# A change to a kernel

A Trainium2 kernel in raw Bass. Each change is traced through the code before it is run; then its result is given, and at the end why.

## The inputs

The reference program's inputs, by name, type and shape:

~~~text
x: float32 [32, 64, 128]
ctx_1024: float32 [32, 64, 128]
fside_BxSx3_0: float32 [32, 64, 3]
L0_attn_gain: float32 []
L0_attn_w_q: float32 [128, 128]
L0_attn_w_k: float32 [128, 128]
L0_attn_w_v: float32 [128, 128]
L0_attn_w_o: float32 [128, 128]
L0_xattn_Wq: float32 [128, 128]
L0_xattn_bq: float32 [128]
L0_xattn_Wk: float32 [128, 128]
L0_xattn_bk: float32 [128]
L0_xattn_Wv: float32 [128, 128]
L0_xattn_bv: float32 [128]
L0_xattn_Wo: float32 [128, 128]
L0_xattn_bo: float32 [128]
L0_ffn_w_gate: int32 [384, 128]
L0_ffn_w_up: int32 [384, 128]
L0_ffn_w_down: int32 [128, 384]
L1_attn_w_q: float32 [128, 128]
L1_attn_s_q: float32 []
L1_attn_b_q: float32 [128]
L1_attn_w_k: float32 [128, 128]
L1_attn_s_k: float32 []
L1_attn_b_k: float32 [128]
L1_attn_w_v: float32 [128, 128]
L1_attn_s_v: float32 []
L1_attn_b_v: float32 [128]
L1_attn_w_o: float32 [128, 128]
L1_attn_s_o: float32 []
L1_attn_b_o: float32 [128]
L1_xattn_Wq: float32 [128, 128]
L1_xattn_bq: float32 [128]
L1_xattn_Wk: float32 [128, 128]
L1_xattn_bk: float32 [128]
L1_xattn_Wv: float32 [128, 128]
L1_xattn_bv: float32 [128]
L1_xattn_Wo: float32 [128, 128]
L1_xattn_bo: float32 [128]
L1_xattn_P: float32 [16, 16]
L1_ffn_w_gate: float32 [384, 128]
L1_ffn_w_up: float32 [384, 128]
L1_ffn_w_down: float32 [128, 384]
L2_attn_w_attn: float32 [128, 384]
L2_attn_w_proj: float32 [128, 128]
L2_xattn_ln_m_g: float32 [128]
L2_xattn_ln_m_b: float32 [128]
L2_xattn_ln_l_g: float32 [128]
L2_xattn_ln_l_b: float32 [128]
L2_xattn_Wq: float32 [128, 1024]
L2_xattn_Wkv: float32 [128, 2048]
L2_xattn_Wout: float32 [1024, 128]
L2_ffn_base_w: float32 [128, 128]
L2_ffn_base_b: float32 [128]
L2_ffn_lora_A: float32 [8, 128, 16]
L2_ffn_lora_B: float32 [8, 16, 128]
L2_ffn_router_w: float32 [8, 128]
L2_ffn_router_b: float32 [8]
L3_attn_Wq: float32 [128, 128]
L3_attn_Wk: float32 [128, 128]
L3_attn_Wv: float32 [128, 128]
L3_attn_conv_q: float32 [128, 4]
L3_attn_conv_k: float32 [128, 4]
L3_attn_conv_v: float32 [128, 4]
L3_attn_Wb: float32 [128, 4]
L3_attn_fir_s: float32 [128, 3]
L3_attn_fir_m: float32 [128, 15]
L3_attn_fir_l: float32 [128, 64]
L3_attn_gW1: float32 [2688, 256]
L3_attn_gb1: float32 [256]
L3_attn_gW2: float32 [256, 20]
L3_attn_gb2: float32 [20]
L3_attn_log_tau: float32 [4]
L3_attn_eps_logit: float32 [4, 5]
L3_attn_norm_w: float32 [32]
L3_attn_Wo: float32 [128, 128]
L3_xattn_Wq: float32 [128, 128]
L3_xattn_bq: float32 [128]
L3_xattn_Wk: float32 [128, 128]
L3_xattn_bk: float32 [128]
L3_xattn_Wv: float32 [128, 128]
L3_xattn_bv: float32 [128]
L3_xattn_Wo: float32 [128, 128]
L3_xattn_bo: float32 [128]
L3_ffn_router_w: float32 [128, 8]
L3_ffn_w1: float32 [8, 128, 128]
L3_ffn_w2: float32 [8, 128, 128]
L3_ffn_shared_gate_up: float32 [128, 256]
L3_ffn_shared_down: float32 [128, 128]
L3_ffn_shared_gate_w: float32 [128, 1]
~~~

## The kernel

This version passes the check below. Parts that the changes do not touch are left out, as marked.

~~~python
from contextlib import ExitStack
import numpy as np
import concourse.bass as bass
from concourse import mybir
ALU = mybir.AluOpType
ACT = mybir.ActivationFunctionType
AX = mybir.AxisListType.X
F32 = mybir.dt.float32
I32 = mybir.dt.int32
P = 128
SEQ = 64
B = 32
NTOK = B * SEQ
NT = NTOK // P
NS = 2
TS = 2
ST = TS * P
SQ = ST // SEQ
NITER = NT // (NS * TS)
H, HD = 16, 8
GR = 4
# ... lines 22 to 31 left out
def constants():
# ... lines 33 to 43 left out
    c["low1"] = (i32 == j32 + 1) & (i32 % 2 == 1)
    c["first_half"] = ((i // 32) % 2 == 0)
    c["ident32"] = (i % 32 == np.arange(32)[None, :])
# ... lines 47 to 52 stand in the diff
    c["sin_sel"] = np.pad(np.where(rows == d % 4, np.where(d < 4, -1.0, 1.0), 0.0), ((0, P - 8), (0, 0)))
    c["cos_sel"] = np.pad((rows - 4 == d % 4) * 1.0, ((0, P - 8), (0, 0)))
    k = np.arange(156)[None, :]
# ... lines 56 to 65 left out
    at, n = {}, 0
    for name, w in widths:
        at[name] = (n, w)
# ... lines 69 to 71 left out
A_W = [("L0a_gain", 1)] + [(f"L0x_{n}", w) for n, w in (("Wq", P), ("Wk", P), ("Wv", P), ("Wo", P), ("bq", 1),
# ... lines 73 to 75 left out
      [(f"L1x_{n}", w) for n, w in (("Wq", P), ("Wk", P), ("Wv", P), ("Wo", P), ("bq", 1), ("bk", 1), ("bv", 1),
       ("bo", P), ("P", H))]
RAW_W = [("L0a_w", 4 * P), ("L1f_w", 9 * P)]
# ... lines 79 to 90 stand in the diff
CW, NCW = offsets(C_W)
class Line:
    def __init__(self, sem, label, known):
        self.sem, self.label, self.known, self.made, self.n = sem, label, known, {}, 0
    def up(self, name=None):
        self.n += 1
        if name:
            assert name not in self.made, name
            self.made[name] = self.n
        return self.sem, 1
    def at(self, name):
        return self.sem, self.known.get((self.label, name), 1)
    def now(self):
        return self.sem, self.n
class Stream:
    def __init__(self, sems, label, known):
        self.pe, self.act, self.dve, self.pool = (Line(s, (label, n), known) for n, s in enumerate(sems))
# ... lines 108 to 110 left out
def bc(ap, axis, n):
    u = ap.unsqueeze(axis)
    shape = list(u.shape)
    shape[axis] = n
    return u.to_broadcast(shape)
def take_turns(programs):
    left = list(programs)
    steps = 0
    while left:
        for p in list(left):
            if next(p, "end") == "end":
# ... lines 122 to 128 stand in the diff
            return es.enter_context(nc.sbuf_tensor(name, shape, dt))
        def sem(name):
            return es.enter_context(nc.semaphore(name))
        X = sb("X", [P, NT, P])
        CT = sb("CT", [P, NTOK])
        CN = sb("CN", [P, NTOK])
# ... lines 135 to 144 stand in the diff
        MASKS = sb("MASKS", [P, 24])
        SM = sb("SM", [P, 64])
        PR5 = sb("PR5", [P, 44])
        PS = [es.enter_context(nc.psum_tensor(f"PS{s}", [P, 4, 512], F32)) for s in range(NS)]
        T, A, V, G, S = nc.tensor, nc.scalar, nc.vector, nc.gpsimd, nc.sync
        engine_names = ("pe", "act", "dve", "pool")
        main = Stream([sem(f"{e}_main") for e in engine_names], "main", known)
        streams = [Stream([sem(f"{e}_stream{s}") for e in engine_names], s, known)
                   for s in range(NS)]
        for s, st in enumerate(streams):
# ... lines 155 to 172 left out
        th = sb("th", [P, NT, 4])
# ... lines 174 to 178 left out
        def cc(name):
            o, w = CONST[name]
            return CC[:, o:o + w]
        def wa(name):
            o, w = AW[name]
            return WA[:, o:o + w]
        def wc(name):
            o, w = CW[name]
            return WC[:, o:o + w]
        ident = cc("ident")
        flat = AR[:, :, :].rearrange("p s n -> p (s n)")
        raw = flat[:, 0:NRAW]
        intw = flat[:, NRAW:NRAW + 9 * P].bitcast(I32)
        ctok = flat[:, 4096:4096 + NTOK].rearrange("p (t d) -> p t d", d=P)
        cnt = flat[:, 4096 + NTOK:4096 + 2 * NTOK].rearrange("p (t d) -> p t d", d=P)
        stat = flat[:, 8704:8704 + NSTAT]
        fs = flat[:, 14336:14336 + NT * 3].rearrange("p (t c) -> p t c", c=3)
        w4 = raw[:, 0:4 * P].rearrange("p (w d) -> p w d", d=P)
        sq4 = flat[:, 14464:14464 + 4 * P].rearrange("p (w d) -> p w d", d=P)
# ... lines 198 to 211 stand in the diff
        S.dma_start(WC[:, :], cw_d).then_inc(wc_there, 16)
        every = [main, *streams]
        names = {}
        def all_done():
            lines = [line for st in every for line in st.lines if line.n]
            for eng in (T, A, V, G, S):
                for line in lines:
                    eng.wait_ge(line.sem, line.n)
            sems = [line.sem.num for st in every for line in st.lines]
# ... lines 221 to 226 left out
        def vector_prologue():
            v, a, g = main.dve, main.act, main.pool
            V.wait_ge(ctx_there, 16)
# ... lines 230 to 232 left out
            for t in range(NT):
                V.bn_aggr(mv2[:, t, :], bn6[:, t, :]).then_inc(*v.up("ctx.var" if t == NT - 1 else None))
# ... lines 235 to 402 left out
        def scalar_norm(st, k):
            yield
            A.wait_ge(*st.pe.at(f"{k}.xt"))
            A.copy(st.xt[:, :], st.ps[:, 0, 0:ST]).then_inc(*st.act.up(f"{k}.xt"))
            yield
# ... lines 408 to 414 left out
        def scalar_values(st, k, bank):
            A.wait_ge(*st.pe.at(f"{k}.values"))
            for g in range(2):
                rows = slice(64 * g, 64 * g + 64)
# ... lines 419 to 450 left out
        def tensor_weigh(st, k, AT, line, ready):
# ... lines 452 to 455 left out
            for r in range(GR):
                T.wait_ge(*line.at(f"{ready}{r}"))
                for h in range(2):
                    for q in range(SQ):
                        o = (r * SQ + q) * P + SEQ * h
                        rows = slice(64 * (q % 2), 64 * (q % 2) + 64)
# ... lines 462 to 490 left out
        def tensor_attention(st, k, w, src, mix=False, rope=False):
# ... lines 492 to 518 left out
            else:
# ... lines 520 to 523 left out
                for q in range(SQ):
                    for r in range(GR):
                        rows = slice(32 * r, 32 * r + 32)
# ... lines 527 to 540 left out
        def scalar_attention(st, k, w, masks=None, mix=None, rope=False, scale_v=1.0):
# ... lines 542 to 545 left out
            if mix is not None:
# ... lines 547 to 551 left out
                for g in range(H):
                    if g % 8 >= 5:
                        A.activation(qp[:, :, g, :], qf.rearrange("p (q t) -> p q t", q=SQ), ACT.Copy,
                                     scale=mix[:, g:g + 1]).then_inc(*a.up(f"{k}.qp{g}"))
            else:
                km = ar[:, 2 * ST:4 * ST].rearrange("p (q h t) -> p q h t", q=SQ, h=2)
                if rope:
# ... lines 559 to 562 left out
                    for n, (dst, mask) in enumerate(((qm, "parity"), (km, "pair"))):
                        A.activation(dst[:, :, 1, :], rq[:, 0, n, :].rearrange("p (q t) -> p q t", q=SQ), ACT.Copy,
                                     scale=cc(mask)[:, 1:2]).then_inc(*a.up(f"{k}.operands" if n else None))
                else:
                    for h in range(2):
                        o = masks + 4 + 2 * h
                        A.activation(km[:, :, h, :], ps[:, 2, 0:ST].rearrange("p (q t) -> p q t", q=SQ), ACT.Identity,
                                     scale=MASKS[:, o:o + 1], bias=MASKS[:, o + 1:o + 2]).then_inc(*a.up())
# ... lines 571 to 582 left out
        def vector_attention(st, k, w, masks=None, mix=None, rope=None, scale_o=1.0):
# ... lines 584 to 634 left out
        def tensor_l0_attention(st):
# ... lines 636 to 638 left out
            vt, mm = ar[:, 1024:1024 + ST], ar[:, 2048:2560]
# ... lines 640 to 649 left out
            for q in range(SQ):
                rows = slice(SEQ * (q % 2), SEQ * (q % 2) + SEQ)
# ... lines 652 to 662 left out
            for q in range(SQ):
                rows = slice(SEQ * (q % 2), SEQ * (q % 2) + SEQ)
# ... lines 665 to 813 left out
        def vector_part_a(st, i):
# ... lines 815 to 827 left out
            V.tensor_reduce(st.sc[:, 4:5], st.xt[:, :], AX, ALU.max, apply_absolute_value=True).then_inc(*v.up())
# ... lines 829 to 840 left out
        V.memset(SM[:, :], 0.0).then_inc(*main.dve.up())
        all_done()
        with nc.Fori(0, NITER) as i:
            steps = [take_turns([part(st, i) for st in streams])
# ... lines 845 to 850 stand in the diff
        TH = [flat[:, 13312 + 1536 * n:14848 + 1536 * n].rearrange("p (k n) -> p k n", k=3) for n in range(2)]
        NC = 4
# ... lines 853 to 857 left out
        def tensor_scale(name, col, after=None):
            p, v = main.pe, main.dve
            if after:
                T.wait_ge(*v.at(f"{after}.scale"))
            T.wait_ge(*v.at(f"{name}.most"))
            T.transpose(bank[7][0:1, 0:P], col, ident).then_inc(*p.up(f"{name}.row"))
            T.wait_ge(*v.at(f"{name}.top"))
            T.matmul(bank[7][:, P:P + 1], lhsT=cc("one_row")[0:1, :], rhs=top[:, :], start=True, stop=True).then_inc(
                *p.up(f"{name}.top"))
        def vector_scale(name, dst, factor=None):
            p, v = main.pe, main.dve
            V.wait_ge(*p.at(f"{name}.row"))
            V.tensor_reduce(top[:, :], bank[7][0:1, 0:P], AX, ALU.max).then_inc(*v.up(f"{name}.top"))
# ... lines 871 to 893 left out
            tensor_scale("up", AM[:, 9:10])
# ... lines 895 to 1018 left out
        def scalar_prepare_c():
            a = main.act
            A.wait_ge(wc_there, 16)
            A.activation(PR5[:, 4:24], wc("L3a_eps"), ACT.Tanh, scale=0.5).then_inc(*a.up("paths.tanh"))
            A.activation(SM[:, 0:4], wc("L3a_tau"), ACT.Abs).then_inc(*a.up())
            A.wait_ge(*a.now())
            A.activation(SM[:, 0:4], SM[:, 0:4], ACT.Exp, scale=-1.0).then_inc(*a.up())
            A.wait_ge(*a.now())
            A.activation(SM[:, 0:4], SM[:, 0:4], ACT.Ln, bias=1.0).then_inc(*a.up("paths.log"))
        def vector_prepare_c():
            a, v, ta = main.act, main.dve, SM[:, 0:4]
            V.wait_ge(*a.at("paths.log"))
            V.scalar_tensor_tensor(ta, wc("L3a_tau"), 0.0, ta, ALU.max, ALU.add).then_inc(*v.up())
            V.tensor_scalar(PR5[:, 4:24], PR5[:, 4:24], 0.1, 0.1, ALU.mult, ALU.add).then_inc(*v.up())
            V.wait_ge(*v.now())
            V.tensor_scalar(ta, ta, 0.5, None, ALU.add).then_inc(*v.up())
            V.tensor_reduce(PR5[:, 28:32], PR5[:, 4:24].rearrange("p (h c) -> p h c", c=5), AX, ALU.add).then_inc(*v.up())
# ... lines 1036 to 1044 stand in the diff
        def tensor_l2_attention(st):
            k, ps, ar = "L2a", st.ps, st.ar
            w = wc("L2a_w")
            dst = ar[:, 1024:2048].rearrange("p (k q h t) -> p k q h t", k=2, q=SQ, h=2)
            yield from tensor_norm(st, k)
            T.wait_ge(*st.act.at(f"{k}.xt"))
# ... lines 1051 to 1058 left out
            for q in range(SQ):
                for r in range(GR):
                    rows = slice(32 * r, 32 * r + 32)
# ... lines 1062 to 1073 left out
        def scalar_l2_attention(st):
            k, ps, ar, a = "L2a", st.ps, st.ar, st.act
            lo, f = ar[:, 0:512], ar[:, 512:1024]
# ... lines 1077 to 1082 left out
            for h in range(2):
                A.activation(dst[:, 1, :, h, :], f[:, ST:2 * ST].rearrange("p (q t) -> p q t", q=SQ), ACT.Copy,
                             scale=cc("pair")[:, h:h + 1]).then_inc(*a.up(f"{k}.keys" if h else None))
# ... lines 1086 to 1091 left out
        def vector_l2_attention(st):
            k, ps, ar, v = "L2a", st.ps, st.ar, st.dve
            lo, f = ar[:, 0:512], ar[:, 512:1024]
# ... lines 1095 to 1127 left out
        def tensor_l2_cross(st):
# ... lines 1129 to 1139 left out
            for half in range(TS):
                k = f"L2x{half}"
                q0 = 2 * half
                kvt = st.kvt[:, q0:q0 + 2, :]
# ... lines 1144 to 1199 left out
        def scalar_l2_cross(st):
# ... lines 1201 to 1206 left out
            A.activation(st.kvt[:, :, SEQ:KV2], ps[:, 0, 0:ST].rearrange("p (q t) -> p q t", q=SQ), ACT.Identity,
                         scale=wc("L2x_lg"), bias=wc("L2x_lb")).then_inc(*a.up("L2x.latents"))
# ... lines 1209 to 1301 left out
                V.tensor_tensor(ties, ties, bc(cc("before").rearrange("p (e j) -> p e j", e=NE), 1, TS),
                                ALU.mult).then_inc(*v.up())
# ... lines 1304 to 1307 left out
        def tensor_l2_ffn(st):
            k, ps, ar = "L2f", st.ps, st.ar
            ws = ar[:, 0:ST].rearrange("p (j n) -> p j n", j=TS)
            wt = ar[:, ST:2 * ST]
# ... lines 1312 to 1342 left out
        def vector_l2_ffn(st):
# ... lines 1344 to 1363 left out
            V.tensor_reduce(mx, lg, AX, ALU.add).then_inc(*v.up())
# ... lines 1365 to 1369 left out
            V.tensor_tensor(lg, lg, bc(mx, 2, NE), ALU.mult).then_inc(*v.up())
# ... lines 1371 to 1381 left out
        def pool_l2_ffn(st):
            k = "L2f"
            yield from pool_norm(st, k)
            G.tensor_tensor(st.xb[:, :, :], st.x[:, :, :], bc(wc("L2f_bb"), 1, TS), ALU.add).then_inc(
# ... lines 1386 to 1403 stand in the diff
                    return ar[:, D0 + base + 256 * k:D0 + base + 256 * k + 256].rearrange("p (n k) -> p n k", k=32)
                self.gram, self.g32 = blocks(0, 1280), blocks(1, 1280)
# ... lines 1406 to 1414 left out
        def tensor_l3_attention(st):
            k, ps, sc, d = "L3a", st.ps, st.sc, Delta(st)
            p, a, v = st.pe, st.act, st.dve
            def products(name, bank, lhs, rhs, pair=0):
                for n in range(8):
                    for b, rows in enumerate(d.quarters):
                        src = d.quarters[b ^ pair]
                        m = T.matmul(ps[rows, bank, n * 32:(n + 1) * 32], lhsT=lhs[src, n, :], rhs=rhs(src, n),
                                     start=True, stop=True)
# ... lines 1424 to 1436 stand in the diff
                for j in range(TS):
                    m = T.matmul(ps[:, 2, 16 + (n * TS + j) * 4:16 + (n * TS + j) * 4 + 4],
# ... lines 1439 to 1450 stand in the diff
                        t0, t1 = j * P + 32 * b, j * P + 32 * (b ^ 1 if b % 2 == 0 else b)
                        for o, t in ((0, t0), (64, t1)):
                            T.matmul(ps[rows, h, o + j * 32:o + j * 32 + 32], lhsT=d.k_t[feats, t0:t0 + 32],
                                     rhs=d.k_t[feats, t:t + 32], start=True, stop=True)
# ... lines 1455 to 1463 left out
            T.wait_ge(*a.at(f"{k}.g32"))
            for n in range(1, 5):
# ... lines 1466 to 1471 stand in the diff
                else:
# ... lines 1473 to 1478 stand in the diff
            products(f"{k}.z", 1, d.g32, lambda src, n: d.yv[src, n, :], pair=1)
            yield
            T.wait_ge(*v.at(f"{k}.z"))
            products(f"{k}.w", 2, d.ttc, lambda src, n: d.zv[src, n, :])
            yield
            T.wait_ge(*v.at(f"{k}.w"))
            for n in range(8):
                for g in range(2):
                    rows = slice(64 * g, 64 * g + 64)
                    m = T.matmul(ps[rows, 0, n * 32:(n + 1) * 32], lhsT=d.lt[rows, n, :], rhs=d.wv[rows, n, :],
# ... lines 1489 to 1499 stand in the diff
                m = T.transpose(ps[0:80, 0, j * P:(j + 1) * P], sc[:, 320 + 80 * j:400 + 80 * j], ident)
            m.then_inc(*p.up(f"{k}.moments"))
# ... lines 1502 to 1508 stand in the diff
            m.then_inc(*p.up(f"{k}.hidden"))
            yield
# ... lines 1511 to 1523 left out
            for j in range(TS):
                m = T.matmul(ps[:, 3, ST + j * P:ST + (j + 1) * P], lhsT=st.ot[:, j * P:(j + 1) * P], rhs=wc("L3a_Wo"),
                             start=True, stop=True)
            m.then_inc(*p.up(f"{k}.out"))
            yield
# ... lines 1529 to 1557 stand in the diff
                   ps[:, :, 0:64].rearrange("p h (j k) -> p h j k", j=TS)).then_inc(*a.up(f"{k}.gc"))
            A.activation(d.g32.rearrange("p (h j) k -> p h j k", h=4),
# ... lines 1560 to 1573 stand in the diff
            yield
            A.wait_ge(*p.at(f"{k}.hidden"))
            for c in range(2):
                A.activation(d.hg[:, c * ST:(c + 1) * ST], ps[:, 1, c * ST:(c + 1) * ST], ACT.Gelu,
                             bias=wc("L3a_gb1")[:, c:c + 1]).then_inc(*a.up(f"{k}.gelu" if c else None))
# ... lines 1579 to 1584 left out
            A.square(d.sq2, d.o).then_inc(*a.up(f"{k}.mixed_squares"))
            A.wait_ge(*p.at(f"{k}.mixture_t"))
            A.copy(st.ot[:, :], ps[:, 3, 0:ST]).then_inc(*a.up(f"{k}.mixture_t"))
            yield
            yield
# ... lines 1590 to 1641 stand in the diff
                            bc(bc(cc("within"), 1, TS), 1, 4), ALU.mult).then_inc(*v.up(f"{k}.local"))
            dd8 = bc(sc[:, 48:56], 2, 32)
            V.tensor_tensor(d.pc, d.gram, bc(cc("low1"), 1, 8), ALU.mult).then_inc(*v.up())
            V.wait_ge(*v.now())
            V.tensor_tensor(d.pc, d.pc, dd8, ALU.mult).then_inc(*v.up())
            V.wait_ge(*v.now())
            V.tensor_tensor(d.tc, bc(cc("ident32"), 1, 8), d.pc, ALU.subtract).then_inc(*v.up())
# ... lines 1649 to 1660 stand in the diff
                    V.wait_ge(*v.now())
                    V.transpose(d.ttc, d.tc).then_inc(*v.up(f"{k}.inverse{n}"))
# ... lines 1663 to 1695 stand in the diff
            vector_rsqrt(v, sc[:, 112:152], raw3[:, 1, :], sc[:, 152:192])
            V.wait_ge(*v.now())
            V.tensor_tensor(stt[:, :, 3], raw3[:, 1, :], sc[:, 112:152], ALU.mult).then_inc(*v.up(f"{k}.moments"))
# ... lines 1699 to 1710 left out
            V.tensor_tensor(lg4, lg4, bc(bc(PR5[:, 0:4], 2, 5), 1, TS), ALU.mult).then_inc(*v.up())
            V.wait_ge(*v.now())
            V.tensor_reduce(mx, lh, AX, ALU.max).then_inc(*v.up())
            V.wait_ge(*v.now())
            V.tensor_tensor(lh, lh, bc(mx, 2, 5), ALU.subtract).then_inc(*v.up(f"{k}.below"))
            yield
            V.wait_ge(*a.at(f"{k}.exps"))
            V.tensor_reduce(mx, lh, AX, ALU.add).then_inc(*v.up())
# ... lines 1719 to 1727 left out
            for j in range(TS):
# ... lines 1729 to 1734 left out
                V.tensor_reduce(d.o[:, j * P:(j + 1) * P], prj.rearrange("p (c n) -> p n c", c=5), AX, ALU.add).then_inc(
# ... lines 1736 to 1738 left out
            V.tensor_reduce(mx, d.sq2.rearrange("p (n d) -> p n d", d=32), AX, ALU.add).then_inc(*v.up())
# ... lines 1740 to 1743 left out
            V.tensor_tensor(oh, oh, bc(sc[:, 112:120], 2, 32), ALU.mult).then_inc(*v.up())
            V.wait_ge(*v.now())
            V.tensor_tensor(oh, oh, bc(wc("L3a_nw"), 1, 8), ALU.mult).then_inc(*v.up(f"{k}.mixture"))
# ... lines 1747 to 1749 left out
                            ALU.add).then_inc(*v.up())
            yield
# ... lines 1752 to 1763 stand in the diff
                G.tensor_tensor(d.up[n], d.gram, bc(cc(f"up{2 ** n}"), 1, 8), ALU.mult).then_inc(*g.up(f"{k}.up{n}"))
            for _ in range(15):
                yield
        def tensor_l3_ffn(st):
# ... lines 1768 to 1770 left out
            T.wait_ge(*st.act.at(f"{k}.xt"))
# ... lines 1772 to 1817 left out
        def vector_l3_ffn(st):
# ... lines 1819 to 1826 left out
            th, hs, he, t4 = ar[:, 0:ST], ar[:, ST:2 * ST], ar[:, 1024:2048], ar[:, 2048:3072]
# ... lines 1828 to 1923 left out
def kernel(**inputs):
# ... lines 1925 to 1928 left out
    def rows(vec):
        return np.broadcast_to(np.reshape(vec, (1, -1)), (P, np.size(vec)))
    def col(vec):
        return np.reshape(vec, (P, 1))
    def chunks(a):
        return a.reshape(-1, P, a.shape[1]).transpose(1, 0, 2).reshape(P, -1)
# ... lines 1935 to 1938 left out
        return np.ascontiguousarray(np.concatenate(parts, axis=1))
    aw = {"L0a_gain": rows(t["L0_attn_gain"])}
    for n, src in (("L0x", "L0_xattn"), ("L1x", "L1_xattn"), ("L3x", "L3_xattn")):
# ... lines 1942 to 1949 left out
    raw = {"L0a_w": np.concatenate([t[f"L0_attn_w_{m}"] for m in "qkvo"], axis=1),
           "L1f_w": np.concatenate([chunks(t["L1_ffn_w_up"]), chunks(t["L1_ffn_w_gate"]), t["L1_ffn_w_down"]], axis=1)}
    intw = np.ascontiguousarray(np.concatenate(
        [t["L0_ffn_w_gate"].T, t["L0_ffn_w_up"].T, chunks(t["L0_ffn_w_down"].T)], axis=1))
    swap = np.arange(P) ^ 4
    cw = dict(aw)
# ... lines 1956 to 1961 left out
    cw["L2f_in"] = np.concatenate([t["L2_ffn_lora_A"].transpose(1, 0, 2).reshape(P, P), t["L2_ffn_router_w"].T], axis=1)
    cw["L2f_base"], cw["L2f_B"] = t["L2_ffn_base_w"].T, t["L2_ffn_lora_B"].reshape(P, P)
    cw["L2f_bb"], cw["L2f_rb"] = rows(t["L2_ffn_base_b"]), rows(t["L2_ffn_router_b"])
# ... lines 1965 to 1972 stand in the diff
    cw["L3a_gb2"], cw["L3a_tau"], cw["L3a_eps"] = rows(a3["gb2"]), rows(a3["log_tau"]), rows(a3["eps_logit"])
    cw["L3a_nw"] = rows(a3["norm_w"])
# ... lines 1975 to 1978 left out
    cw["L3f_gu"], cw["L3f_down"] = f3["shared_gate_up"], f3["shared_down"]
    arrays = {
        "in_x": t["x"].reshape(NTOK, P), "in_ctx": t["ctx_1024"].reshape(NTOK, P),
# ... lines 1982 to 1988 stand in the diff
        nc = bacc.Bacc("TRN2", target_bir_lowering=False, num_devices=1)
        aps = [nc.dram_tensor(n, a.shape, mybir.dt.from_np(a.dtype), kind="ExternalInput").ap() for n, a in arrays.items()]
        out = nc.dram_tensor("out_0", (NTOK, P), F32, kind="ExternalOutput").ap()
        known = decoder(nc, *aps, out, known)
    r = run(nc, [arrays], core_ids=[0])
    return r.results[0]["out_0"].reshape(B, SEQ, P)
~~~

## The check

Each version is built for the chip and then run in the instruction-level simulator with its race detector on. The run must end, and the outputs must be finite and agree with the reference within bounds. A version can fail by a data race, a semaphore race, a deadlock, NaN or inf, wrong values, a read of memory that it has not written, or a refusal by the build. The simulator fills memory that was never written with NaN and refuses most reads of bytes that still belong to an earlier tile.

## Change 1, to the kernel above

~~~diff
--- before.py
+++ after.py
@@ -47,6 +47,8 @@
     c["head_bias"] = np.where(i // HD == j // HD, 0.0, -1e30)
     c["parity"] = ((i // HD) % 2 == np.arange(2)[None, :])
     c["pair"] = ((i // (2 * HD)) % 2 == np.arange(2)[None, :])
+    j64 = np.arange(64)[None, :]
+    c["short_sum"] = (i % 32 == j64 % 32) & ((i // 32 == 3) == (j64 // 32 == 0))
     c["headsel"] = (i // 32 == np.arange(4)[None, :])
     d = np.arange(P) % HD
     rows = np.arange(8)[:, None]
@@ -79,12 +81,14 @@
 C_W = [("L2a_w", 3 * P), ("L2a_Wo", P), ("L2x_mg", 1), ("L2x_mb", 1), ("L2x_lg", 1), ("L2x_lb", 1),
        ("L2x_Wq", 1024), ("L2x_Wkv", 2048), ("L2x_Wo", 1024),
        ("L2f_in", P + NE), ("L2f_base", P), ("L2f_B", P), ("L2f_bb", P), ("L2f_rb", NE),
-       ("L3a_w", 3 * P), ("L3a_Wb", 4), ("L3a_conv", 12), ("L3a_fir", 82), ("L3a_gW1", 256), ("L3a_gb1", 2),
+       ("L3a_w", 3 * P), ("L3a_Wb", 4), ("L3a_cw", 12 * P), ("L3a_gW1", 256), ("L3a_gb1", 2),
        ("L3a_gW2", 40), ("L3a_gb2", 20), ("L3a_tau", 4), ("L3a_eps", 20), ("L3a_nw", 32), ("L3a_Wo", P),
        ("L3x_Wq", P), ("L3x_Wk", P), ("L3x_Wv", P), ("L3x_Wo", P), ("L3x_bq", 1), ("L3x_bk", 1), ("L3x_bv", 1),
        ("L3x_bo", P), ("L3x_Wqp", P), ("L3x_Wkp", P), ("L3x_bqp", 1), ("L3x_bkp", 1),
        ("L3f_in", NE + 1), ("L3f_w1", NE * P), ("L3f_w2", NE * P), ("L3f_gu", 2 * P), ("L3f_down", P)]
 NSTAT = 20 * 256
+FILTERS = ((3, 0), (15, 3), (64, 18))
+NFD = 82 * 32
 CONST, NCONST = offsets(CONST_W)
 AW, NAW = offsets(A_W)
 RAW, NRAW = offsets(RAW_W)
@@ -122,7 +126,7 @@
                 left.remove(p)
         steps += 1
     return steps
-def decoder(nc, x, ctx_in, coords, const_d, aw_d, raw_d, intw_d, cw_d, stat_d, out, known):
+def decoder(nc, x, ctx_in, coords, const_d, aw_d, raw_d, intw_d, cw_d, stat_d, fd_d, out, known):
     es = ExitStack()
     with es:
         def sb(name, shape, dt=F32):
@@ -135,10 +139,11 @@
         ROT = sb("ROT", [P, 2, NTOK])
         XT = ROT[:, 0, :]
         CC = sb("CC", [P, NCONST])
-        WA = sb("WA", [P, NAW])
+        PA = sb("PA", [P, NAW + 13 * P])
+        WA, FD = PA[:, 0:NAW], PA[:, 0:NFD]
+        L0A = PA[:, NAW:NAW + 4 * P].rearrange("p (w d) -> p w d", d=P)
+        L0F = PA[:, NAW + 4 * P:NAW + 13 * P].rearrange("p (w d) -> p w d", d=P)
         WC = sb("WC", [P, NCW])
-        L0A = sb("L0A", [P, 4, P])
-        L0F = sb("L0F", [P, 9, P])
         L1F = sb("L1F", [P, 9, P])
         G1S = sb("G1S", [P, 256])
         AR = sb("AR", [P, NS, ARENA])
@@ -198,14 +203,14 @@
         w9 = raw[:, 4 * P:13 * P].rearrange("p (b k) -> p b k", k=32)
         q9 = flat[:, 15104:15104 + 9 * P].rearrange("p (b k) -> p b k", k=32)
         assert NRAW + 9 * P <= 4096
-        ctx_there, cc_there, raw_there, intw_there, wa_there, fs_there, x_there, stat_there, wc_there = (
-            sem(f"{n}_there") for n in ("ctx", "const", "raw", "intw", "wa", "coords", "x", "stat", "wc"))
+        ctx_there, cc_there, raw_there, intw_there, wa_there, fs_there, x_there, stat_there, wc_there, fd_there = (
+            sem(f"{n}_there") for n in ("ctx", "const", "raw", "intw", "wa", "coords", "x", "stat", "wc", "fd"))
         out_written = sem("out_written")
         S.dma_start(ctok, ctx_in.rearrange("(t p) d -> p t d", p=P)).then_inc(ctx_there, 16)
         S.dma_start(CC[:, :], const_d).then_inc(cc_there, 16)
         S.dma_start(raw, raw_d).then_inc(raw_there, 16)
         S.dma_start(intw, intw_d).then_inc(intw_there, 16)
-        S.dma_start(WA[:, :], aw_d).then_inc(wa_there, 16)
+        S.dma_start(WA, aw_d).then_inc(wa_there, 16)
         S.dma_start(fs, coords.rearrange("(t p) c -> p t c", p=P)).then_inc(fs_there, 16)
         S.dma_start(X[:, :, :], x.rearrange("(t p) d -> p t d", p=P)).then_inc(x_there, 16)
         S.dma_start(stat, stat_d).then_inc(stat_there, 16)
@@ -845,6 +850,7 @@
                      for part in (tensor_part_a, scalar_part_a, vector_part_a, pool_part_a)]
             assert len(set(steps)) == 1, steps
             all_done()
+        S.dma_start(FD, fd_d).then_inc(fd_there, 16)
         U = flat[:, 0:6144].rearrange("p (k n) -> p k n", k=3)
         Gt = flat[:, 6144:12288].rearrange("p (k n) -> p k n", k=3)
         XQ = [flat[:, 12288 + 512 * n:12800 + 512 * n] for n in range(2)]
@@ -1036,9 +1042,15 @@
             V.wait_ge(*v.now())
             V.reciprocal(PR5[:, 0:4], ta).then_inc(*v.up())
             V.tensor_scalar(PR5[:, 24:28], PR5[:, 28:32], -1.0, 1.0, ALU.mult, ALU.add).then_inc(*v.up())
+        def pool_prepare_c():
+            G.wait_ge(wc_there, 16)
+            for n in range(3):
+                w4c = wc("L3a_cw")[:, 4 * n * P:4 * (n + 1) * P].rearrange("p (k c) -> p k c", k=4)
+                G.tensor_tensor(w4c, w4c, bc(wc("L3a_w")[:, n * P:(n + 1) * P], 1, 4), ALU.mult).then_inc(*main.pool.up())
         tensor_l1_ffn()
         scalar_l1_ffn()
         scalar_prepare_c()
+        pool_prepare_c()
         vector_l1_ffn()
         vector_prepare_c()
         all_done()
@@ -1386,18 +1398,20 @@
                 *st.pool.up(f"{k}.xb"))
             for _ in range(3):
                 yield
-        FILTERS = ((3, 0), (15, 3), (64, 18))
-        TAPS = [(tap, n) for tap in range(64) for n in range(3) if tap < FILTERS[n][0]]
         class Delta:
             def __init__(self, st):
                 ar, sc, ps, D0 = st.ar, st.sc, st.ps, 3072
-                self.s3, self.fir = ar[:, 0:768], ar[:, 768:1536]
-                self.q_t, self.k_t, self.v_t = (ar[:, k * ST:(k + 1) * ST] for k in range(3))
+                self.s3 = ar[:, 0:768]
+                self.q_t, self.k_t = (ar[:, k * ST:(k + 1) * ST] for k in range(2))
+                self.xtp = st.kvt[:, :, 0:SEQ + 3]
+                self.xts = [st.kvt[:, 2 * j:2 * j + 2, 3:SEQ + 3] for j in range(TS)]
+                self.fir = [ar[:, o:o + 512] for o in (D0 + 2560, D0 + 3072, D0 + 3584, 768)]
+                self.early_squares = ar[:, D0 + 2560:D0 + 3584]
                 self.paths = ar[:, 1536:2816].rearrange("p (j c n) -> p j c n", j=TS, c=5)
                 self.bv = ar[:, 2816:3072].rearrange("p (j n) -> p j n", j=TS)
-                self.cb = ar[:, D0:D0 + 804].rearrange("p (n t) -> p n t", t=SEQ + 3)
                 self.acc, self.th = ar[:, D0 + 804:D0 + 1572], ar[:, D0 + 1572:D0 + 2340]
                 self.vp = ar[:, D0 + 5120:D0 + 5120 + SQ * 127].rearrange("p (q t) -> p q t", q=SQ)
+                self.v_t = self.vp[:, :, 63:127]
                 self.beta, self.dd, self.br = (sc[:, o:o + 8].rearrange("p (h j) -> p h j", j=TS) for o in (8, 48, 56))
                 self.ss, self.rr = (sc[:, o:o + 16].rearrange("p (k h j) -> p k h j", k=2, j=TS) for o in (16, 32))
                 def blocks(k, base):
@@ -1424,13 +1438,17 @@
                 m.then_inc(*p.up(name))
             yield from tensor_norm(st, k)
             T.wait_ge(*a.at(f"{k}.xt"))
+            T.wait_ge(*st.pool.at(f"{k}.padded"))
             for n in range(3):
-                T.matmul(ps[:, n // 2, (n % 2) * ST:(n % 2 + 1) * ST], lhsT=wc("L3a_w")[:, n * P:(n + 1) * P],
-                         rhs=st.xt[:, :], start=True, stop=True)
-            for j in range(TS):
-                m = T.matmul(ps[:, 2, j * 4:j * 4 + 4], lhsT=st.xt[:, j * P:(j + 1) * P], rhs=wc("L3a_Wb"),
-                             start=True, stop=True)
-            m.then_inc(*p.up(f"{k}.qkv"))
+                for tap in range(4):
+                    o = (4 * n + tap) * P
+                    m = T.matmul(ps[:, n // 2, (n % 2) * ST:(n % 2 + 1) * ST], lhsT=wc("L3a_cw")[:, o:o + P],
+                                 rhs=d.xtp[:, :, tap:tap + SEQ], start=(tap == 0), stop=(tap == 3))
+                if n:
+                    m.then_inc(*p.up(f"{k}.{'qkv'[n]}"))
+            for j in range(TS):
+                m = T.matmul(ps[:, 2, j * 4:j * 4 + 4], lhsT=d.xts[j], rhs=wc("L3a_Wb"), start=True, stop=True)
+            m.then_inc(*p.up(f"{k}.beta"))
             yield
             T.wait_ge(*a.at(f"{k}.squares"))
             for n in range(2):
@@ -1439,12 +1457,30 @@
                                  lhsT=d.acc[:, n * ST + j * P:n * ST + (j + 1) * P], rhs=cc("headsel"),
                                  start=True, stop=True)
             m.then_inc(*p.up(f"{k}.norms"))
-            for j in range(TS):
-                m = T.transpose(ps[:, 3, j * P:(j + 1) * P], d.v_t[:, j * P:(j + 1) * P], ident)
+            T.wait_ge(*a.at(f"{k}.v"))
+            for j in range(TS):
+                m = T.transpose(ps[:, 3, j * P:(j + 1) * P], d.v_t[:, 2 * j:2 * j + 2, :], ident)
             m.then_inc(*p.up(f"{k}.v_tokens"))
-            yield
-            T.wait_ge(*a.at(f"{k}.path4"))
-            T.wait_ge(*v.at(f"{k}.bv"))
+            T.wait_ge(fd_there, 16)
+            T.wait_ge(*v.at(f"{k}.norms"))
+            T.wait_ge(*a.at(f"{k}.path_v"))
+            def tap_blocks(n, tap, c, o, first, last):
+                K, at = FILTERS[n]
+                for r, rows in enumerate(d.quarters):
+                    mm = T.matmul(ps[32 * c:32 * c + 32, r, o:o + ST], lhsT=FD[rows, (at + tap) * 32:(at + tap) * 32 + 32],
+                                  rhs=d.vp[rows, :, 64 - K + tap:128 - K + tap], start=first, stop=last)
+                return mm
+            for g in range(16):
+                for c in range(4):
+                    tap_blocks(2, 4 * g + c, c, 0, g == 0, g == 15)
+            for g in range(5):
+                for c in range(3):
+                    m = tap_blocks(1, 3 * g + c, c, ST, g == 0, g == 4)
+                if g < 3:
+                    tap_blocks(0, g, 3, ST, g == 0, g == 2)
+            m.then_inc(*p.up(f"{k}.fir"))
+            yield
+            T.wait_ge(*a.at(f"{k}.fir3"))
             for j in range(TS):
                 for h, feats in enumerate(d.quarters):
                     for b, rows in enumerate(d.quarters):
@@ -1466,6 +1502,16 @@
                 T.wait_ge(*st.pool.at(f"{k}.up{n}"))
                 T.wait_ge(*v.at(f"{k}.inverse{n - 1}"))
                 products(f"{k}.up{n}", 0, d.up[n], lambda src, n: d.tc[src, n, :])
+                if n == 1:
+                    for j in range(TS):
+                        short = ps[:, 3 - j, ST * j:ST * j + ST].rearrange("p (f n) -> p f n", f=2)
+                        for r in range(GR):
+                            T.matmul(short[:, :, 32 * r:32 * r + 32], lhsT=d.fir[r][:, ST + j * P:ST + (j + 1) * P],
+                                     rhs=cc("short_sum"), start=True, stop=True)
+                            o = ST + j * P + 32 * r
+                            m = T.matmul(ps[:, 3, o:o + 32], lhsT=d.fir[r][:, j * P:(j + 1) * P], rhs=cc("ident32"),
+                                         start=True, stop=True)
+                    m.then_inc(*p.up(f"{k}.filtered"))
                 T.wait_ge(*v.at(f"{k}.scaled{n}"))
                 if n < 4:
                     products(f"{k}.step{n}", 1, d.ttc, lambda src, n: d.pc[src, n, :])
@@ -1473,6 +1519,7 @@
                     products(f"{k}.step{n}", 2, d.pc, lambda src, n: d.ttc[src, n, :])
                 yield
             T.wait_ge(*v.at(f"{k}.inverse4"))
+            T.wait_ge(*v.at(f"{k}.bv"))
             products(f"{k}.y", 0, d.ttc, lambda src, n: d.bv[src, n % TS, 32 * (n // TS):32 * (n // TS) + 32])
             yield
             T.wait_ge(*v.at(f"{k}.y"))
@@ -1489,11 +1536,6 @@
                                  start=True, stop=True)
             m.then_inc(*p.up(f"{k}.delta"))
             yield
-            T.wait_ge(*v.at(f"{k}.path3"))
-            for j in range(TS):
-                for n in range(3):
-                    m = T.transpose(ps[:, j, n * P:(n + 1) * P], d.fir[:, n * ST + j * P:n * ST + (j + 1) * P], ident)
-            m.then_inc(*p.up(f"{k}.filtered"))
             yield
             T.wait_ge(*v.at(f"{k}.moments"))
             for j in range(TS):
@@ -1502,7 +1544,8 @@
             yield
             T.wait_ge(*a.at(f"{k}.moments"))
             for c in range(2):
-                T.matmul(ps[:, 1, c * ST:(c + 1) * ST], lhsT=wc("L3a_gW1")[:, c * P:(c + 1) * P], rhs=st.xt[:, :],
+                T.matmul(ps[:, 1, c * ST:(c + 1) * ST], lhsT=wc("L3a_gW1")[:, c * P:(c + 1) * P],
+                         rhs=d.xtp[:, :, 3:SEQ + 3],
                          start=True, stop=False)
                 m = T.matmul(ps[:, 1, c * ST:(c + 1) * ST], lhsT=G1S[0:80, c * P:(c + 1) * P], rhs=d.sT,
                              start=False, stop=True)
@@ -1529,29 +1572,29 @@
         def scalar_l3_attention(st):
             k, ps, sc, d = "L3a", st.ps, st.sc, Delta(st)
             p, a, v, g = st.pe, st.act, st.dve, st.pool
-            yield from scalar_norm(st, k)
-            A.wait_ge(*p.at(f"{k}.qkv"))
+            yield
+            A.wait_ge(*p.at(f"{k}.xt"))
+            A.copy(d.xtp[:, :, 3:SEQ + 3], ps[:, 0, 0:ST].rearrange("p (q t) -> p q t", q=SQ)).then_inc(*a.up(f"{k}.xt"))
+            yield
+            A.wait_ge(*p.at(f"{k}.k"))
+            A.activation(d.th[:, 0:512], ps[:, 0, :], ACT.Tanh, scale=0.5).then_inc(*a.up(f"{k}.tanh_qk"))
+            A.wait_ge(*p.at(f"{k}.v"))
+            A.activation(d.th[:, 512:768], ps[:, 1, 0:ST], ACT.Tanh, scale=0.5).then_inc(*a.up(f"{k}.tanh_v"))
+            A.wait_ge(*p.at(f"{k}.beta"))
             A.activation(d.beta.rearrange("p h j -> p j h"), ps[:, 2, 0:8].rearrange("p (j h) -> p j h", h=4), ACT.Tanh,
                          scale=0.5).then_inc(*a.up(f"{k}.beta"))
+            yield
+            A.wait_ge(*v.at(f"{k}.twice_qk"))
+            A.square(d.acc[:, 0:512], d.s3[:, 0:512]).then_inc(*a.up(f"{k}.squares"))
+            A.wait_ge(*v.at(f"{k}.twice_v"))
             A.wait_ge(*g.at(f"{k}.padded"))
-            A.copy(d.cb[:, 0:8, 3:SEQ + 3], ps[:, 0, :].rearrange("p (n t) -> p n t", t=SEQ)).then_inc(*a.up())
-            A.copy(d.cb[:, 8:12, 3:SEQ + 3], ps[:, 1, 0:ST].rearrange("p (n t) -> p n t", t=SEQ)).then_inc(
-                *a.up(f"{k}.projected"))
-            A.wait_ge(*a.now())
-            for n in range(3):
-                A.activation(d.acc[:, n * ST:(n + 1) * ST].rearrange("p (q t) -> p q t", q=SQ),
-                             d.cb[:, 4 * n:4 * n + 4, 0:SEQ], ACT.Copy, scale=wc("L3a_conv")[:, 4 * n:4 * n + 1]).then_inc(
-                    *a.up(f"{k}.tap{n}"))
-            A.wait_ge(*v.at(f"{k}.convolved"))
-            A.activation(d.th, d.acc, ACT.Tanh, scale=0.5).then_inc(*a.up(f"{k}.tanh"))
-            yield
-            A.wait_ge(*v.at(f"{k}.twice_silu"))
-            A.activation(d.s3, d.s3, ACT.Copy, scale=0.5).then_inc(*a.up(f"{k}.silu"))
-            A.wait_ge(*a.now())
-            A.square(d.acc[:, 0:512], d.s3[:, 0:512]).then_inc(*a.up(f"{k}.squares"))
+            A.activation(d.v_t, d.s3[:, 512:768].rearrange("p (q t) -> p q t", q=SQ), ACT.Copy, scale=0.5).then_inc(
+                *a.up(f"{k}.v"))
             A.wait_ge(*p.at(f"{k}.v_tokens"))
-            for j in range(TS):
-                A.copy(d.paths[:, j, 4, :], ps[:, 3, j * P:(j + 1) * P]).then_inc(*a.up(f"{k}.path4" if j else None))
+            A.copy(d.paths[:, :, 3, :], ps[:, 3, 0:ST].rearrange("p (j n) -> p j n", j=TS)).then_inc(*a.up(f"{k}.path_v"))
+            A.wait_ge(*p.at(f"{k}.fir"))
+            for r in range(GR):
+                A.copy(d.fir[r], ps[:, r, :]).then_inc(*a.up(f"{k}.fir{r}"))
             yield
             A.wait_ge(*p.at(f"{k}.grams"))
             A.copy(d.gram.rearrange("p (h j) k -> p h j k", h=4),
@@ -1560,14 +1603,20 @@
                          ps[:, :, 64:128].rearrange("p h (j k) -> p h j k", j=TS), ACT.Copy,
                          scale=cc("first_half")).then_inc(*a.up(f"{k}.g32"))
             yield
-            for _ in range(8):
-                yield
             A.wait_ge(*p.at(f"{k}.filtered"))
-            for j in range(TS):
-                A.copy(d.paths[:, j, 0:3, :], ps[:, j, 0:3 * P].rearrange("p (c n) -> p c n", c=3)).then_inc(
-                    *a.up(f"{k}.paths{j}"))
+            A.copy(d.paths[:, 0, 0:3, :], ps[:, 3, 0:3 * P].rearrange("p (f n) -> p f n", f=3)).then_inc(*a.up())
+            A.copy(d.paths[:, 1, 2, :], ps[:, 3, 3 * P:4 * P]).then_inc(*a.up())
+            A.copy(d.paths[:, 1, 0:2, :], ps[:, 2, ST:2 * ST].rearrange("p (f n) -> p f n", f=2)).then_inc(
+                *a.up(f"{k}.filtered"))
             A.wait_ge(*a.now())
-            A.square(d.pr, st.ar[:, 1536:2816]).then_inc(*a.up(f"{k}.path_squares"))
+            A.square(d.early_squares.rearrange("p (j n) -> p j n", j=TS), d.paths[:, :, 0:4, :].rearrange(
+                "p j c n -> p j (c n)")).then_inc(*a.up(f"{k}.early_squares"))
+            yield
+            for _ in range(7):
+                yield
+            A.wait_ge(*v.at(f"{k}.path_delta"))
+            A.square(d.pr[:, 0:ST].rearrange("p (j n) -> p j n", j=TS), d.paths[:, :, 4, :]).then_inc(
+                *a.up(f"{k}.path_squares"))
             yield
             A.wait_ge(*p.at(f"{k}.moments"))
             A.copy(d.sT, ps[0:80, 0, 0:ST]).then_inc(*a.up(f"{k}.moments"))
@@ -1590,52 +1639,32 @@
         def vector_l3_attention(st):
             k, ps, sc, d = "L3a", st.ps, st.sc, Delta(st)
             p, a, v, g = st.pe, st.act, st.dve, st.pool
-            at_tap = [0, 0, 0]
-            def taps(lo, hi):
-                V.wait_ge(*g.at(f"{k}.v_padded"))
-                for tap, n in TAPS[lo:hi]:
-                    K, o = FILTERS[n]
-                    f4 = d.fir[:, n * ST:(n + 1) * ST].rearrange("p (q t) -> p q t", q=SQ)
-                    src = d.vp[:, :, 64 - K + tap:128 - K + tap]
-                    wt = wc("L3a_fir")[:, o + tap:o + tap + 1]
-                    if tap == 0:
-                        V.tensor_scalar(f4, src, wt, None, ALU.mult).then_inc(*v.up())
-                    else:
-                        V.wait_ge(v.sem, at_tap[n])
-                        V.scalar_tensor_tensor(f4, src, wt, f4, ALU.mult, ALU.add).then_inc(*v.up())
-                    at_tap[n] = v.n
             yield from vector_norm(st, k)
+            V.wait_ge(*a.at(f"{k}.tanh_qk"))
+            V.scalar_tensor_tensor(d.s3[:, 0:512], d.th[:, 0:512], 1.0, ps[:, 0, :], ALU.add, ALU.mult).then_inc(
+                *v.up(f"{k}.twice_qk"))
+            V.wait_ge(*a.at(f"{k}.tanh_v"))
+            V.scalar_tensor_tensor(d.s3[:, 512:768], d.th[:, 512:768], 1.0, ps[:, 1, 0:ST], ALU.add, ALU.mult).then_inc(
+                *v.up(f"{k}.twice_v"))
+            yield
             V.wait_ge(*a.at(f"{k}.beta"))
             V.tensor_scalar(d.beta, d.beta, 0.5, 0.5, ALU.mult, ALU.add).then_inc(*v.up())
-            V.wait_ge(*a.at(f"{k}.projected"))
-            for n in range(3):
-                o4 = d.acc[:, n * ST:(n + 1) * ST].rearrange("p (q t) -> p q t", q=SQ)
-                V.wait_ge(*a.at(f"{k}.tap{n}"))
-                for tap in range(1, 4):
-                    if tap > 1:
-                        V.wait_ge(*v.now())
-                    V.scalar_tensor_tensor(o4, d.cb[:, 4 * n:4 * n + 4, tap:tap + SEQ],
-                                           wc("L3a_conv")[:, 4 * n + tap:4 * n + tap + 1], o4, ALU.mult,
-                                           ALU.add).then_inc(*v.up(f"{k}.convolved" if n == 2 and tap == 3 else None))
-            yield
-            V.wait_ge(*a.at(f"{k}.tanh"))
-            V.scalar_tensor_tensor(d.s3, d.th, 1.0, d.acc, ALU.add, ALU.mult).then_inc(*v.up(f"{k}.twice_silu"))
             V.wait_ge(*p.at(f"{k}.norms"))
             V.tensor_scalar(d.ss.rearrange("p k h j -> p k j h"), ps[:, 2, 16:32].rearrange("p (k j h) -> p k j h", k=2, h=4),
-                            1e-6, None, ALU.add).then_inc(*v.up())
+                            4e-6, None, ALU.add).then_inc(*v.up(f"{k}.norms"))
+            V.wait_ge(*v.now())
             vector_rsqrt(v, sc[:, 32:48], sc[:, 16:32], sc[:, 256:272])
             V.reciprocal(d.dd, d.ss[:, 1, :, :]).then_inc(*v.up())
             V.wait_ge(*v.now())
             V.tensor_tensor(d.dd, d.dd, d.beta, ALU.mult).then_inc(*v.up())
             V.tensor_tensor(d.br, d.rr[:, 1, :, :], d.beta, ALU.mult).then_inc(*v.up())
             V.wait_ge(*v.now())
-            V.wait_ge(*a.at(f"{k}.path4"))
+            V.wait_ge(*a.at(f"{k}.path_v"))
             for j in range(TS):
                 V.tensor_tensor(d.bv[:, j, :].rearrange("p (h d) -> p h d", h=4),
-                                ps[:, 3, j * P:(j + 1) * P].rearrange("p (h d) -> p h d", h=4), bc(d.br[:, :, j], 2, 32),
+                                d.paths[:, j, 3, :].rearrange("p (h d) -> p h d", h=4), bc(d.br[:, :, j], 2, 32),
                                 ALU.mult).then_inc(*v.up(f"{k}.bv" if j else None))
             yield
-            taps(0, 6)
             V.wait_ge(*a.at(f"{k}.g32"))
             V.tensor_tensor(d.lt.rearrange("p (h j) k -> p h j k", h=4),
                             ps[:, :, 128:256].rearrange("p h (j k) -> p h j k", j=TS),
@@ -1649,12 +1678,25 @@
             V.wait_ge(*v.now())
             V.transpose(d.ttc, d.tc).then_inc(*v.up(f"{k}.inverse0"))
             yield
-            done = 6
+            stt = sc[:, 320:480].rearrange("p (n s) -> p n s", s=4)
+            raw3 = sc[:, 480:600].rearrange("p (s n) -> p s n", s=3)
+            def moments(s_, c, src, **kw):
+                V.tensor_reduce(raw3[:, s_, :].rearrange("p (j n) -> p j n", j=TS)[:, :, 4 * c.start:4 * c.stop],
+                                src, AX, ALU.add, **kw).then_inc(*v.up())
+            def path_heads(c):
+                return d.paths[:, :, c, :].rearrange("p j c (h d) -> p j (c h) d", d=32)
+            early, late = slice(0, 4), slice(4, 5)
             for n in range(1, 5):
                 V.wait_ge(*p.at(f"{k}.up{n}"))
                 V.tensor_tensor(d.pc, d.bank[0], dd8, ALU.mult).then_inc(*v.up(f"{k}.scaled{n}"))
-                taps(done, done + 10)
-                done += 10
+                if n == 2:
+                    V.wait_ge(*a.at(f"{k}.filtered"))
+                    moments(0, early, path_heads(early))
+                elif n == 3:
+                    moments(2, early, path_heads(early), apply_absolute_value=True)
+                elif n == 4:
+                    V.wait_ge(*a.at(f"{k}.early_squares"))
+                    moments(1, early, d.early_squares.rearrange("p (j n d) -> p j n d", j=TS, d=32))
                 V.wait_ge(*p.at(f"{k}.step{n}"))
                 if n < 4:
                     V.tensor_tensor(d.tc, d.tc, d.bank[1], ALU.subtract).then_inc(*v.up())
@@ -1663,33 +1705,26 @@
                 else:
                     V.tensor_tensor(d.ttc, d.ttc, d.bank[2], ALU.subtract).then_inc(*v.up(f"{k}.inverse4"))
                 yield
-            taps(done, done + 10)
             V.wait_ge(*p.at(f"{k}.y"))
             V.tensor_copy(d.yv, d.bank[0]).then_inc(*v.up(f"{k}.y"))
             yield
-            taps(done + 10, done + 18)
             V.wait_ge(*p.at(f"{k}.z"))
             V.tensor_tensor(d.zv, d.bank[1], dd8, ALU.mult).then_inc(*v.up(f"{k}.z"))
             yield
-            taps(done + 18, done + 26)
             V.wait_ge(*p.at(f"{k}.w"))
             V.tensor_tensor(d.wv, d.yv, d.bank[2], ALU.subtract).then_inc(*v.up(f"{k}.w"))
             yield
-            taps(done + 26, len(TAPS))
             V.wait_ge(*p.at(f"{k}.delta"))
             for j in range(TS):
-                V.tensor_tensor(d.paths[:, j, 3, :].rearrange("p (h d) -> p h d", h=4),
+                V.tensor_tensor(d.paths[:, j, 4, :].rearrange("p (h d) -> p h d", h=4),
                                 ps[:, 0, 0:256].rearrange("p (h j d) -> p h j d", h=4, j=TS)[:, :, j, :],
-                                bc(d.rr[:, 0, :, j], 2, 32), ALU.mult).then_inc(*v.up(f"{k}.path3" if j else None))
-            yield
-            stt = sc[:, 320:480].rearrange("p (n s) -> p n s", s=4)
-            raw3 = sc[:, 480:600].rearrange("p (s n) -> p s n", s=3)
-            V.wait_ge(*a.at(f"{k}.paths1"))
-            V.wait_ge(*v.now())
-            V.tensor_reduce(raw3[:, 0, :], d.p4, AX, ALU.add).then_inc(*v.up())
-            V.tensor_reduce(raw3[:, 2, :], d.p4, AX, ALU.add, apply_absolute_value=True).then_inc(*v.up())
+                                bc(d.rr[:, 0, :, j], 2, 32), ALU.mult).then_inc(*v.up(f"{k}.path_delta" if j else None))
+            yield
+            V.wait_ge(*v.now())
+            moments(0, late, path_heads(late))
+            moments(2, late, path_heads(late), apply_absolute_value=True)
             V.wait_ge(*a.at(f"{k}.path_squares"))
-            V.tensor_reduce(raw3[:, 1, :], d.pr.rearrange("p (n d) -> p n d", d=32), AX, ALU.add).then_inc(*v.up())
+            moments(1, late, d.pr[:, 0:ST].rearrange("p (j n d) -> p j n d", j=TS, d=32))
             V.wait_ge(*v.now())
             for s in range(3):
                 V.tensor_scalar(stt[:, :, s], raw3[:, s, :], 1.0 / 32, None, ALU.mult).then_inc(*v.up())
@@ -1752,12 +1787,10 @@
         def pool_l3_attention(st):
             k, d, g = "L3a", Delta(st), st.pool
             G.wait_ge(*st.dve.at("L2f.x"))
-            G.memset(d.cb[:, :, 0:3], 0.0).then_inc(*g.up())
+            G.memset(d.xtp[:, :, 0:3], 0.0).then_inc(*g.up())
             G.memset(d.vp[:, :, 0:63], 0.0).then_inc(*g.up(f"{k}.padded"))
             yield from pool_norm(st, k)
             yield
-            G.wait_ge(*st.act.at(f"{k}.silu"))
-            G.tensor_copy(d.vp[:, :, 63:127], d.v_t.rearrange("p (q t) -> p q t", q=SQ)).then_inc(*g.up(f"{k}.v_padded"))
             yield
             G.wait_ge(*st.act.at(f"{k}.gc"))
             for n in range(1, 5):
@@ -1965,8 +1998,14 @@
     a3 = {n[len("L3_attn_"):]: v for n, v in t.items() if n.startswith("L3_attn_")}
     cw["L3a_w"] = np.concatenate([a3["Wq"], a3["Wk"], a3["Wv"]], axis=1)
     cw["L3a_Wb"], cw["L3a_Wo"] = a3["Wb"], a3["Wo"]
-    cw["L3a_conv"] = np.concatenate([a3["conv_q"], a3["conv_k"], a3["conv_v"]], axis=1)
-    cw["L3a_fir"] = np.concatenate([a3["fir_s"], a3["fir_m"], a3["fir_l"]], axis=1)
+    cw["L3a_cw"] = rows(np.stack([a3[f"conv_{n}"].T for n in "qkv"]))
+    fir = np.concatenate([a3["fir_s"], a3["fir_m"], a3["fir_l"]], axis=1)
+    fd = np.zeros((P, fir.shape[1], 32), np.float32)
+    fd[np.arange(P), :, np.arange(P) % 32] = fir
+    path = [0, 1, 2, 4, 3]
+    gates = a3["gW1"][P:].reshape(5, -1, 256)[path].reshape(-1, 256)
+    a3["gW2"] = a3["gW2"].reshape(256, 4, 5)[:, :, path].reshape(256, 20)
+    a3["gb2"], a3["eps_logit"] = (a3[n].reshape(4, 5)[:, path] for n in ("gb2", "eps_logit"))
     cw["L3a_gW1"] = a3["gW1"][0:P]
     cw["L3a_gb1"] = a3["gb1"].reshape(2, P).T
     cw["L3a_gW2"] = chunks(a3["gW2"])
@@ -1982,7 +2021,7 @@
         "in_coords": t["fside_BxSx3_0"].reshape(NTOK, 3),
         "in_const": np.ascontiguousarray(np.concatenate(list(constants().values()), axis=1)),
         "in_aw": pack(aw, A_W), "in_raw": pack(raw, RAW_W), "in_intw": intw, "in_cw": pack(cw, C_W),
-        "in_stat": np.ascontiguousarray(chunks(a3["gW1"][P:])),
+        "in_stat": np.ascontiguousarray(chunks(gates)), "in_fd": fd.reshape(P, NFD),
     }
     known = {}
     for _ in range(2):
~~~

### Trace

1. The diff, hunk by hunk.
 - Constants: adds `short_sum`, [128, 64].
 - `C_W`: `L3a_conv` 12 and `L3a_fir` 82 go, `L3a_cw` 1536 comes. `FILTERS` moves up, and `NFD` = 2624.
 - `decoder` gains `fd_d`. `WA`, `L0A` and `L0F` become views of `PA`, and `FD` is `PA[:, 0:2624]`.
 - Semaphore `fd_there` is added, and the `FD` load follows the part A loop.
 - `pool_prepare_c` scales `L3a_cw` in place.
 - `Delta`: `xtp` and `xts` in `st.kvt`, four `fir` tiles, `early_squares`, and `v_t` inside `vp`.
 - Tensor: convolution folded into 12 matmuls; FIR by 32x32 tiles into four banks; `filtered` moved to n == 1.
 - Scalar, vector and pool: new names, no halving of q and k, early moments, v as path 3 and delta as path 4.
 - Host: `fd`, and the path permutation of gates, `gW2`, `gb2` and `eps_logit`.

2. Does `FD` fit in `PA`, and is anything live under it? `PA` has NAW + 1664 columns, so NAW must reach 960. The printed widths give at least 512 for L0x and 512 + 3 + 128 + 16 = 659 for L1x, together above 1171. The sum fits. The load is issued after the `all_done()` that ends part A, where S waits on every line. L0A, L0F and the L0x/L1x weights are printed as part A's data. `T.wait_ge(fd_there, 16)` guards the tile reads, and 16 is the full DMA count by the Trainium skill's DMA page.

3. Is the weight folding right? Inside `rows(...)`, `np.stack(...)` has shape (3, 4, P), so tap block (4n+tap)*P holds the output channel weights. `w4c` multiplies by `L3a_w[:, nP:(n+1)P]` broadcast on axis 1. GpSimd reads and writes SBUF only. `main.pool.up()` is drained by `all_done()` before part C. For t = 0, tap 0 reads `xtp[0]`, a pad; tap 3 reads `xtp[3]`, token 0. At t = 63, tap 3 reads 66, the last column of `xtp`. The old code tapped `cb` at the same offsets, and projection and tapping commute.

4. Who writes `xtp`? Pool zeroes columns 0:3 after `L2f.x`; ACT copies 3:67 under `a.xt`. T waits for `a.xt` and `padded`. Its last reader, the hidden matmul, was changed to `d.xtp` as well. kvt reaches column KV2, and the latents fill SEQ:KV2 with 64 columns per q, so 67 is inside. The L2x users come before `L2f.x`.

5. PSUM during the projections. q and k accumulate one after another in bank 0, halves 0:256 and 256:512. The k group's start clears the bank's bits, but q's group is already stopped and its data stays. `p.k` releases ACT on bank 0 while T moves to bank 1, and `p.v` releases bank 1 while T writes beta in bank 2. DVE reads bank 0 after `tanh_qk`, when ACT has moved on. T's norms write bank 2 after `a.squares`, which follows ACT's beta read on its in-order queue. No bank is shared at one time.

6. FIR tiles. `tap_blocks` writes `ps[32c:32c+32, r, o:o+256]` from row quarter r. Could two row tiles meet in one bank? Row tile r uses bank r only, which meets the Trainium skill's rule on row tiles in its PSUM page. Before them T waits for `v.norms` (bank 2 read, and banks 0 and 1 read earlier by DVE) and `a.path_v` (bank 3 read). Long taps: g=0 gives 0..3, g=7 gives 28..31, g=15 gives 60..63; the last slice is 63:127 of 127. Medium: 3g+c covers 0..14 with slices 49:113 to 63:127. Short: g 0..2 on quadrant 3. FD index tops at 18+63 = 81 of 82.

7. Do the accumulation groups clear one another? Each (bank r, quadrant c) has its own long group, stopped at g=15, before the medium or short start in that quadrant. The zero region is bank × quadrant, so quadrants are independent. Bits cleared by the second group touch nothing still accumulating.

8. Reduction of partials. `ident32` sums all four quadrants of the long half. `short_sum` columns 0:32 select rows 96:128 (short) and 32:64 select rows 0:96 (medium). For j=0 they land in bank 3, 0:256, long in 256:384. For j=1 they land in bank 2, 256:512, long in bank 3, 384:512. The three ACT copies match. Output [128, 2, 32] holds 64 elements, as the rhs does.

9. Could these writes meet readers? Bank 3's gram data is read by ACT before `g32` and by DVE for `lt` before `inverse0`; T waits for both. T's next bank 2 write is step 4, after `scaled4`; DVE waited for `a.filtered` at n=2, so ACT has finished reading.

10. `early_squares` covers `fir[0]` and `fir[1]`. ACT writes it after `p.filtered`, an increment on the last matmul of the loop that reads them. PE matmuls complete in order by the Trainium skill's TensorE page. `fir[3]` at 768:1280 is clear of `s3` (0:768) and `paths` (from 1536). Whether `d.up` or the other blocks overlap D0+2560 to D0+4096 stands in left-out lines and is open.

11. Scaling. q and k stay doubled: ss is 4 times with 4e-6, rr is half, dd is a quarter. Gram times dd is unchanged. The output takes 4 (q·k) × 1/2 (br) × 1/2 (rr0) = 1. v is halved on its way into `vp`, so `bv` and the filters see the right v.

12. Moments. `raw3` per j has 20 columns; early fills 0:16 and late 16:20. `path_heads` merges c stride 128 with four heads of 32, which is regular. The squares view (2, 16, 32) is 1024 elements. `early_squares` is waited for at n=4. The late sums follow `V.wait_ge(*v.now())`, and the one of the squares also follows `path_squares`. On the host, `path` swaps 3 and 4 in gates, `gW2`, `gb2` and `eps_logit` alike.

13. Do the turns still agree? From the first post-norm section: ACT old is 1+1+1+8+1 = 12, new is 1+1+1+1+7+1 = 12. T, DVE and pool keep their counts. Section 3 runs squares, norms, `a.v`, v_tokens, path_v with `v.norms`, fir, then the copies: no wait points back. ACT's section 13 waits for `path_delta` from DVE's section 12, and DVE's section 13 waits for `path_squares`. No cycle forms.

14. Space and shapes. Growth is 1442 + 64 columns, 6024 bytes per partition; the total cannot be formed from the printed lines. `T.transpose` now takes a [128, 2, 64] input for a [128, 128] output, with matching element counts; a stricter shape check in the builder is not shown, and the Trainium skill does not say.

15. Weighing. The riskiest new access is the FIR write over all four banks, closed by `T.wait_ge(*v.at(f"{k}.norms"))` and the `path_v` wait. What stays open is the unseen block layout, the space total and 3-D operand acceptance. No printed line leads to a failure, so the forecast is a pass.

Verdict before the run: it passes the check (chance of passing: 73 in 100).

### Result

The version was refused by the build.

~~~text
AssertionError: matmul: the stationary operand (lhsT) lowers to [[512, 128], [128, 2], [1, 64]], which must be a [K, M] pattern with exactly one free dimension (got 3 dims including the partition dim); slice or rearrange lhsT so its free dims merge (the compiler back end: "RHS AP can only have one free dimension")
  line 1950, in decoder: steps = [take_turns([part(st, i) for st in streams])
  line 125, in take_turns: if next(p, "end") == "end":
  line 1913, in tensor_part_c: yield from tensor_l3_attention(st)
  line 1450, in tensor_l3_attention: m = T.matmul(ps[:, 2, j * 4:j * 4 + 4], lhsT=d.xts[j], rhs=wc("L3a_Wb"), start=True, stop=True)
~~~

## Trying a fix

The builder refuses the beta matmul in `tensor_l3_attention`: its stationary operand lowers to [[512, 128], [128, 2], [1, 64]], 128 partitions and two free dims. The change replaced a contiguous slice of `st.xt` with `d.xts[j]`, two rows of `kvt`. Rows lie 128 apart, but only 64 columns of each are taken, so they cannot merge. The same slip stands in the transpose of `d.v_t[:, 2 * j:2 * j + 2, :]`, whose rows lie 127 apart; a transpose computes in.T @ identity, so its input is likely the stationary operand. A repair needs one free dim in both. Beta can take one 64-token row per matmul into its half of the partitions. The transpose can read contiguous `s3[:, 512:768]`, which holds twice v, so the `path_v` copy must halve it. The padded moving operands may stay.

~~~diff
--- before.py
+++ after.py
@@ -1405,5 +1405,5 @@
                 self.q_t, self.k_t = (ar[:, k * ST:(k + 1) * ST] for k in range(2))
                 self.xtp = st.kvt[:, :, 0:SEQ + 3]
-                self.xts = [st.kvt[:, 2 * j:2 * j + 2, 3:SEQ + 3] for j in range(TS)]
+                self.xts = [st.kvt[:, q, 3:SEQ + 3] for q in range(SQ)]
                 self.fir = [ar[:, o:o + 512] for o in (D0 + 2560, D0 + 3072, D0 + 3584, 768)]
                 self.early_squares = ar[:, D0 + 2560:D0 + 3584]
@@ -1448,5 +1448,7 @@
                     m.then_inc(*p.up(f"{k}.{'qkv'[n]}"))
             for j in range(TS):
-                m = T.matmul(ps[:, 2, j * 4:j * 4 + 4], lhsT=d.xts[j], rhs=wc("L3a_Wb"), start=True, stop=True)
+                for b in range(2):
+                    m = T.matmul(ps[64 * b:64 * b + 64, 2, j * 4:j * 4 + 4], lhsT=d.xts[2 * j + b], rhs=wc("L3a_Wb"),
+                                 start=True, stop=True)
             m.then_inc(*p.up(f"{k}.beta"))
             yield
@@ -1460,5 +1462,5 @@
             T.wait_ge(*a.at(f"{k}.v"))
             for j in range(TS):
-                m = T.transpose(ps[:, 3, j * P:(j + 1) * P], d.v_t[:, 2 * j:2 * j + 2, :], ident)
+                m = T.transpose(ps[:, 3, j * P:(j + 1) * P], d.s3[:, 512 + j * P:512 + (j + 1) * P], ident)
             m.then_inc(*p.up(f"{k}.v_tokens"))
             T.wait_ge(fd_there, 16)
@@ -1592,5 +1594,6 @@
                 *a.up(f"{k}.v"))
             A.wait_ge(*p.at(f"{k}.v_tokens"))
-            A.copy(d.paths[:, :, 3, :], ps[:, 3, 0:ST].rearrange("p (j n) -> p j n", j=TS)).then_inc(*a.up(f"{k}.path_v"))
+            A.activation(d.paths[:, :, 3, :], ps[:, 3, 0:ST].rearrange("p (j n) -> p j n", j=TS), ACT.Copy,
+                         scale=0.5).then_inc(*a.up(f"{k}.path_v"))
             A.wait_ge(*p.at(f"{k}.fir"))
             for r in range(GR):
~~~

Each stationary operand now has one free dim. The two beta halves fill partitions 0:64 and 64:128, and `beta` is raised by the last of them. `a.v` follows ACT's wait for `twice_v`, so `s3` is written before the transposes, and halving by 0.5 is exact. No increment count changes. The risk lies in what the refusal hid: `short` as a 3-D output with a 2-D moving operand, the unseen block layout around the `fir` tiles, and the bounds on values. Chance of passing: 72 in 100.

The patched version passed the check.

The run confirms that both stationary operands are now accepted and that the program meets the bounds; the patched version was not run on a chip. The patch cures the fault for the check. It adds no wait or copy, and gives up only `v_t` as the transpose's source and one matmul per `j` for beta, now two. That the transpose would have been refused was a hedged inference; no run tested its hunk alone.

## Why change 1 failed

By the build's message, the stationary operand may have exactly one free dimension, so in a slice whose elements lie one apart the rows must follow one another without a gap: 64 taken elements need a row step of 64. The moving operand is not held to this: `d.xtp` stays split in the patched version. Before the change, `st.xt[:, j * P:(j + 1) * P]` and the old `d.v_t[:, j * P:(j + 1) * P]` were dense.

On a chip. The build refuses this version, so no program exists and nothing reaches a chip.

The trace in hindsight. Step 14 came closest. It raised a shape question only about `T.transpose`, compared element counts ("matching element counts"), and set the rest aside. No step asked it of `lhsT=d.xts[j]`: step 4 covered who writes `xtp`, and step 5 only the bank that beta lands in. Step 15 left "3-D operand acceptance" open and forecast a pass all the same.

The printed code showed the gap. `self.xtp = st.kvt[:, :, 0:SEQ + 3]` needs rows of at least 67 elements, and `xts` takes 64 of each.

Step 14's suspicion about the transpose was reasonable, and the patched version no longer has that operand. Step 15's "No printed line leads to a failure" is false.

To carry over. When a matmul or transpose is moved from a dense tile to a slice of a padded one, work out the steps of the stationary operand and check that its free dimensions merge into one; equal element counts do not show that.
